# A change to a kernel

A Trainium2 kernel in raw Bass. Each change is traced through the code before it is run; then its result is given, and at the end why.

## The inputs

From the reference program:

~~~python
kernel_name = 'mk_gnn_preln_d4_gnn_r16_35f5d2'
~~~

The reference program's inputs, by name, type and shape:

~~~text
x: float32 [6250, 64]
src: int32 [200000]
dst: int32 [200000]
edge_weight1: float32 [200000, 1]
L1_gnn_W1: float32 [64, 32]
L1_gnn_a_src1: float32 [32]
L1_gnn_a_dst1: float32 [32]
L1_gnn_b1: float32 [32]
L1_gnn_W2: float32 [32, 64]
L1_gnn_a_src2: float32 [64]
L1_gnn_a_dst2: float32 [64]
L1_gnn_b2: float32 [64]
L2_gnn_weight: float32 [64, 64]
L2_gnn_att: float32 [128]
L2_gnn_bias: float32 [64]
L3_gnn_W1: float32 [129, 128]
L3_gnn_b1: float32 [128]
L3_gnn_W2: float32 [257, 64]
L3_gnn_b2: float32 [64]
~~~

## The kernel

This version passes the check below. Parts that the changes do not touch are left out, as marked.

~~~python
import concourse.bass as bass
from concourse import mybir
from contextlib import ExitStack
N = 6250
E = 200000
D = 64
BLK = 128
NB = -(-N // BLK)
NP = NB * BLK
CHUNKS = 7
CB = NB // CHUNKS
CW = CB * BLK
HALF = CW // 2
NH = 2 * CHUNKS
GRP = 7
NGRP = NB // GRP
TQ = -(-HALF // BLK)
LAP = TQ * BLK - HALF
WIN = 16
NWIN = NP // WIN
HT = 16
TILES = -(-E // (BLK * HT)) * HT
G = -(-TILES // BLK)
FULL = (E // BLK) // BLK
KEY = 64
A0 = 25
A1 = NB - A0
BQ = NWIN // 4
SUB = 8
SUBS = BLK // SUB
ST = 3
CAP = ST * BLK
PACK = 512
WS = 7
SS = 4
WH = HALF // WIN
UNIT = 0.25
LN_EPS = 1e-5
DEN_EPS = 1e-16
NORM_EPS = 1e-12
SLOPE = 0.2
# ... lines 42 to 45 left out
ALU = mybir.AluOpType
LINK = mybir.dt.uint8
ACT = mybir.ActivationFunctionType
AX = mybir.AxisListType
def gnn_kernel(nc, ap, out):
    ctx = ExitStack()
    with ctx:
        def sb(name, shape, dt):
            return ctx.enter_context(nc.sbuf_tensor("sb_" + name, shape, dt))
        def sem(name):
            return ctx.enter_context(nc.semaphore(name))
        counts = nc.dram_tensor("counts", (NH + 1, BLK, NB, HALF), fp16, kind="Internal").ap()
        linked = nc.dram_tensor("linked", (NP + HALF, NP), LINK, kind="Internal").ap()
        bounds_dram = nc.dram_tensor("bounds_dram", (2, NWIN), i32, kind="Internal").ap()
        records = nc.dram_tensor("records", (TILES * BLK + PACK, 2), fp32, kind="Internal").ap()
        starts_dram = nc.dram_tensor("starts_dram", (2 * NWIN,), i32, kind="Internal").ap()
        X = sb("X", [BLK, NB, D], fp32)
        ident = sb("ident", [BLK, BLK], fp32)
        ident16 = sb("ident16", [BLK, BLK], fp16)
        unit16 = sb("unit16", [BLK, BLK], fp16)
        unscale = sb("unscale", [D + 1, D + 1], fp32)
        zero16 = sb("zero16", [BLK, BLK], fp16)
        iota_f = sb("iota_f", [BLK, BLK], fp32)
        iota_b = sb("iota_b", [BLK, BLK], fp16)
        zero_b = sb("zero_b", [BLK, 4 * NB], bf16)
        ones = sb("ones", [BLK, BLK], fp32)
        fold = sb("fold", [BLK, D + 1], fp32)
        part = sb("part", [BLK, 1], fp32)
        out_deg = sb("out_deg", [BLK, NB], fp32)
        ea_sum = sb("ea_sum", [BLK, NB], fp32)
        deg = sb("deg", [BLK, NB], fp32)
        sub_rows = sb("sub_rows", [BLK, 2, SUBS], fp32)
        misfit = sb("misfit", [BLK, 4], fp32)
        ARENA = 184 * 1024
        arena = sb("arena", [BLK, ARENA // 4], fp32)
        def view(offset, shape, dt):
            size = 1 if dt == LINK else 2 if dt in (fp16, bf16) else 4
            for s in shape[1:]:
                size *= s
            words = -(-size // 4)
            assert offset % 4 == 0 and offset + 4 * words <= ARENA, (offset, shape)
            v = arena[0:shape[0], offset // 4:offset // 4 + words]
            if dt != fp32:
                v = v.bitcast(dt)
            if len(shape) == 3:
                v = v[:, 0:shape[1] * shape[2]].rearrange("p (a b) -> p a b", a=shape[1])
            if len(shape) == 4:
                v = v[:, 0:shape[1] * shape[2] * shape[3]].rearrange("p (a b c) -> p a b c", a=shape[1], b=shape[2])
            return v, offset + 4 * words
        psum = ctx.enter_context(nc.psum_tensor("psum", [BLK, 8, 512], fp32))
        def banks(first, count):
            return psum[:, first:first + count, :].rearrange("p k n -> p (k n)")
        SL = 4
        stage, o = view(0, [BLK, 2, NB * HALF], fp16)
# ... lines 100 to 209 left out
        def phase_end(eng, k):
            eng.drain().then_inc(phase_done, 1)
            eng.wait_ge(phase_done, 5 * k)
        def phase_reached(eng):
            eng.drain().then_inc(phase_done, 1)
        block = ctx.enter_context(nc.Block())
        halves16 = unit16[:].rearrange("p (t n) -> p t n", t=2)
        def part_at(i, q):
            return i * (2 * BLK - LAP) + BLK if q else i * (2 * BLK)
        def ap1(v):
            return v.rearrange("p o n -> p (o n)")
        CS = 4
        LS = 7
        HIN, o = view(0, [BLK, NB, D], fp32)
        AGG, o = view(o, [BLK, NB * (D + 1)], fp32)
        at = o
        H12, o = view(o, [BLK, NB, 2 * D], bf16)
        H3, o = view(o, [BLK, NB, D + 1], bf16)
        HF, _ = view(at, [BLK, NB * (D + 1)], fp32)
        cnt, at = view(o, [BLK, CS, GRP * CW], fp16)
# ... lines 230 to 232 left out
        at = o
        ROW2, o = view(o, [BLK, NP], fp32)
        junk, _ = view(at, [BLK, NP], fp16)
        US, _ = view(at, [BLK, NB, 2 * D], fp32)
        DE, _ = view(at - 4 * NP, [BLK, NB, 2], fp32)
        XC, at = view(at - 4 * NP, [BLK, NB, D], fp32)
        SQ, at = view(at, [BLK, NB, D], fp32)
        GI, _ = view(o + 2 * CW * 4, [BLK, NB, D], fp32)
        YE, o = view(o, [BLK, 5, CW], fp32)
        PW, o = view(o, [BLK, 4, CW], fp32)
        TA, o = view(o, [BLK, CW], fp32)
        TB, o = view(o, [BLK, CW], fp32)
        TD = YE[:, 0, :]
        DET = YE[0:2, 1, :]
        MA, MB = ROW1[:, CW:2 * CW], ROW1[:, 2 * CW:3 * CW]
# ... lines 248 to 255 left out
        low = sb("low", [BLK, 1], fp32)
# ... lines 257 to 259 left out
        row = {k: sb("row_" + k, [BLK, n], fp32) for k, n in
               (('L1_gnn_b1', 32), ('L1_gnn_b2', D), ('L2_gnn_bias', D), ('L3_gnn_b2', D), ('we2', D))}
# ... lines 262 to 281 left out
        cnt_in = [sem("cnt_in%d" % g) for g in range(NGRP)]
        cnt_free = sem("cnt_free")
# ... lines 284 to 287 left out
        agg_done = sem("agg_done")
        agg_kept = sem("agg_kept")
        agg_turned = sem("agg_turned")
# ... lines 291 to 303 left out
        TURN = 4
        ROWS = CHUNKS * NB
        def load_counts(sp, L):
            with sp.Fori(0, CHUNKS) as c:
                for g in range(NGRP):
                    before = g - CS if g >= CS else g - NGRP + (CS if g + CS < NGRP else 0)
                    sp.wait_ge(cnt_free, c * NGRP + (L * ROWS // GRP + CS + 1 + before))
                    to = cnt[:, g % CS, :].rearrange("p (a t d) -> p a t d", a=GRP, t=2)
                    for t in range(2):
                        sp.dma_start(to[:, :, t, :], counts[bass.ds(c * 2 + (t + 1), 1), :, g * GRP:(g + 1) * GRP, :].rearrange("o b a d -> b (o a) d")
                                     ).then_inc(cnt_in[g], 16)
        def slot(r, slots):
            return slots if r == NB - 1 else r % slots
        def counts_of(g, j):
            return cnt[:, g % CS, j * CW:(j + 1) * CW]
        @block.sync
        def _(sp):
# ... lines 321 to 372 left out
            with sp.If(fast == 1):
                with sp.Fori(0, NWIN // WS) as i:
                    for s in range(WS):
                        sp.wait_ge(rel_ready, i * WS + s + 1)
                        packed = sp.value_load(starts[0:1, bass.ds(i * 2 * WS + 2 * s, 1)], min_val=0, max_val=(TILES * BLK - CAP) * PACK)
                        for k in range(2):
                            first = packed // PACK + packed % PACK if k else packed // PACK
                            sp.dma_start(rec[:, s, k, :], records[bass.ds(first, CAP), :].rearrange("(p t) c -> p (t c)", p=BLK)).then_inc(rec_in[s], 16)
            with sp.If(fast == 0):
                with sp.Fori(0, NH) as h:
# ... lines 383 to 431 left out
        def _(pool):
# ... lines 433 to 453 left out
            def self_loops(h):
                pool.wait_ge(stage_full, h + 1)
                odd = h % 2
                for k in range(3):
                    blk_at = (h // 2) * CB + odd * 4 + k
                    at = stage[:, bass.ds(odd, 1), bass.ds(blk_at * HALF + odd * (BLK // 2) + k * BLK, BLK)]
                    nc.gpsimd.tensor_tensor(ap1(at), ap1(at), unit16[:], ALU.add)
                at = stage[:, bass.ds(odd, 1), bass.ds(((h // 2) * CB + 3) * HALF + 3 * BLK - odd * 3 * BLK, BLK // 2)]
                nc.gpsimd.tensor_tensor(ap1(at), ap1(at), ap1(halves16[:, bass.ds(odd, 1), :]), ALU.add)
                pool.drain().then_inc(stage_ready, 1)
            fast = pool.value_load(starts[0:1, 2 * NWIN:2 * NWIN + 1], min_val=0, max_val=1)
            with pool.If(fast == 1):
# ... lines 466 to 468 left out
                def keys_of(w, s, i, whole):
                    pool.wait_ge(rec_in[s], i * 128 + 32 * (whole + 1))
                    pool.wait_ge(keys_ready, w + 1)
                    both = rec[:, s, :, :].rearrange("p k (t c) -> p (k t) c", c=2)
                    nc.gpsimd.tensor_tensor(key_rel[:, s, :], both[:, :, 0], neg_key[:, bass.ds(w, 1)].broadcast_to([BLK, 2 * ST]), ALU.add)
                    nc.gpsimd.tensor_copy(src_rel[:, s, :], both[:, :, 1]).then_inc(rel_ready, 1)
                AHEAD = 6
# ... lines 476 to 491 left out
        def _(dve):
            def root(k):
                dve.drain().then_inc(root_in, 1)
                dve.wait_ge(root_out, k)
                nc.vector.reciprocal(stat[1][:], stat[1][:])
                dve.drain()
            def per_node(v, width=D):
                return v[:].unsqueeze(2).broadcast_to([BLK, NB, width])
            def per_feature(v, width=D):
                return v[:].unsqueeze(1).broadcast_to([BLK, NB, width])
            def layernorm_relu(k, XC=XC, SQ=SQ, HIN=HIN):
                nc.vector.tensor_reduce(stat[0][:], X[:], AX.X, ALU.add)
                dve.drain()
                nc.vector.tensor_scalar(stat[0][:], stat[0][:], 1.0 / D, None, ALU.mult)
                dve.drain()
                nc.vector.tensor_tensor(XC[:], X[:], per_node(stat[0]), ALU.subtract)
                dve.drain()
                nc.vector.tensor_tensor(SQ[:], XC[:], XC[:], ALU.mult)
                dve.drain()
                nc.vector.tensor_reduce(stat[2][:], SQ[:], AX.X, ALU.add)
                dve.drain()
                nc.vector.tensor_scalar(stat[2][:], stat[2][:], 1.0 / D, LN_EPS, ALU.mult, ALU.add)
                root(k)
                nc.vector.tensor_tensor(HIN[:], XC[:], per_node(stat[1]), ALU.mult)
                dve.drain()
                nc.vector.tensor_scalar(HIN[:], HIN[:], 0.0, None, ALU.max)
                dve.drain()
            def split_features(HIN=HIN, XC=XC, H12=H12, H3=H3):
                nc.vector.tensor_copy(H12[:, :, 0:D], HIN[:])
                nc.vector.memset(H3[:, :, D:D + 1], 1.0)
                dve.drain()
                nc.vector.tensor_tensor(XC[:], HIN[:], H12[:, :, 0:D], ALU.subtract)
                dve.drain()
                nc.vector.tensor_copy(H12[:, :, D:2 * D], XC[:])
                dve.drain()
                nc.vector.tensor_tensor(H3[:, :, 0:D], XC[:], H12[:, :, D:2 * D], ALU.subtract)
            def l0_features(HIN, XC, SQ, H12, H3):
                layernorm_relu(1, XC, SQ, HIN)
                nc.vector.tensor_copy(stat[2][:], out_deg[:])
                root(2)
                nc.vector.tensor_tensor(HIN[:], HIN[:], per_node(stat[1]), ALU.mult)
                dve.drain()
                split_features(HIN, XC, H12, H3)
            dve.wait_ge(iotas_done, 1)
            nc.vector.tensor_copy(iota_b[:], iota_f[:])
            nc.vector.tensor_scalar(ident[:], iota_f[:], part[:, 0:1], None, ALU.is_equal)
            dve.drain()
            nc.vector.tensor_copy(ident16[:], ident[:])
            nc.vector.tensor_scalar(unit16[:], ident[:], UNIT, None, ALU.mult)
            nc.vector.tensor_scalar(unscale[:], ident[0:D + 1, 0:D + 1], 1.0 / UNIT, None, ALU.mult)
            nc.vector.memset(fold[:], 0.0)
            dve.drain()
            nc.vector.tensor_tensor(fold[:, 0:D], ident[:, 0:D], ident[:, D:2 * D], ALU.add)
            dve.drain()
            nc.vector.tensor_scalar(fold[:, 0:D], fold[:, 0:D], 1.0 / UNIT, None, ALU.mult)
            nc.vector.tensor_scalar(sub_rows[:, 1, :], iota_f[:, 0:SUBS], float(SUB), None, ALU.mult)
            dve.drain()
            nc.vector.tensor_scalar(sub_rows[:, 0, :], sub_rows[:, 1, :], part[:, 0:1], 0.0, ALU.subtract, ALU.is_gt)
            dve.drain()
            nc.vector.tensor_scalar(sub_rows[:, 1, :], sub_rows[:, 1, :], part[:, 0:1], float(-SUB), ALU.subtract, ALU.is_gt)
            dve.drain()
            nc.vector.tensor_tensor(sub_rows[:, 1, :], sub_rows[:, 1, :], sub_rows[:, 0, :], ALU.subtract)
            dve.wait_ge(edges_in, 12 * 16)
            nc.vector.tensor_copy(raw[:, 3, :], dst_i[:])
            nc.vector.tensor_single_scalar(tmp_i[:], src_i[:], 7, ALU.arith_shift_right)
            dve.drain()
            nc.vector.tensor_copy(raw[:, 2, :], tmp_i[:])
            dve.drain()
# ... lines 560 to 563 left out
            dst3 = raw[:, 3, :].rearrange("p (g e) -> p g e", g=G)
            nc.vector.tensor_reduce(tile_lo[:], dst3, AX.X, ALU.min)
            nc.vector.tensor_reduce(tile_hi[:], dst3, AX.X, ALU.max)
            nc.vector.memset(hilo[:], 0.0)
            dve.drain()
# ... lines 569 to 708 left out
                                                    key_iota.rearrange("p a d -> p (a d)"), key_t[:, bass.ds(i * 2 + t, 1)],
                                                    neg_key[:, bass.ds(w, 1)], ALU.subtract, ALU.is_equal)
                            last = nc.vector.tensor_scalar(ap1(hot_src[:, bass.ds(v % SL, 1), t * BLK:(t + 1) * BLK]), iota_b[:],
                                                    srcb_t[:, bass.ds(i * 2 + t, 1)], None, ALU.is_equal)
                        last.then_inc(keys_ready, 1)
                        dve.reg_add(visits, visits, 1)
            phase_end(dve, 4)
            def count_sums(n):
                with dve.Fori(0, CHUNKS) as c:
                    dve.wait_ge(agg_turned, c + n)
                    dve.wait_ge(agg_done, c + (n + 1))
                    nc.vector.tensor_copy(TB[0:D + 1, :].rearrange("p (t d) -> p t d", t=2), psum[0:D + 1, 2:4, 0:HALF]).then_inc(agg_kept, 1)
            AGG3 = AGG[:, 0:NB * (D + 1)].rearrange("p (a f) -> p a f", a=NB)
            for (_, fo, _, a_both, a_rows, _, _, _) in att:
                nc.vector.tensor_scalar(a_rows[:], ones[0:fo, :], a_both[:, 0:1], None, ALU.mult)
            with dve.If(fast == 0):
                l0_features(HIN, XC, SQ, H12, H3)
            with dve.If(fast == 1):
                nc.vector.tensor_tensor(HIN[:], L12[:, :, 0:D], L12[:, :, D:2 * D], ALU.add)
                dve.drain()
                nc.vector.tensor_tensor(HIN[:], HIN[:], L3p[:, :, 0:D], ALU.add)
            phase_end(dve, 5)
            with dve.If(fast == 0):
                count_sums(0)
            phase_end(dve, 6)
            nc.vector.tensor_copy(deg[:], AGG3[:, :, D])
            nc.vector.tensor_tensor(XC[:], AGG3[:, :, 0:D], HIN[:], ALU.subtract)
            dve.drain()
            nc.vector.tensor_scalar(stat[2][:], deg[:], -1.0, 1.0, ALU.add, ALU.max)
            root(3)
            nc.vector.tensor_tensor(XC[:], XC[:], per_node(stat[1]), ALU.mult)
# ... lines 740 to 743 left out
            for l, (ki, fo, W, a_both, a_rows, _, _, _) in enumerate(att):
# ... lines 745 to 794 left out
                def exponent(r, c):
                    nc.vector.scalar_tensor_tensor(YE[:, slot(r, 4), :], ROW1[:, bass.ds(c * CW, CW)], sj8[:, r:r + 1],
                                                   ROW2[:, bass.ds(c * CW, CW)], ALU.add, ALU.max).then_inc(y_ready, 1)
                def chunk(c, last):
                    for r in range(NB):
                        if r + 2 < NB or not last:
                            if r >= 2 and r + 2 != NB - 1:
                                back = 2 if r + 2 < NB else 3
                                dve.wait_ge(p_ready, c * NB + (l * ROWS + r + 1 - back))
                            exponent((r + 2) % NB, c + (r + 2) // NB)
                        g, j = divmod(r, GRP)
                        if j == 0:
                            dve.wait_ge(cnt_in[g], c * 32 + 32 * ((1 + l) * CHUNKS + 1))
                        dve.wait_ge(e_ready, c * NB + (l * ROWS + r + 1))
                        if r < NB - 1:
                            dve.wait_ge(p_used, c * NB + (l * ROWS + (r if r < 3 else r + 1)))
                        nc.vector.scalar_tensor_tensor(PW[:, slot(r, 3), :], YE[:, slot(r, 4), :], 1.0, counts_of(g, j),
                                                       ALU.min, ALU.mult).then_inc(p_ready, 1)
                        if j == GRP - 1:
                            dve.drain().then_inc(cnt_free, 1)
                exponent(0, 0)
                exponent(1, 0)
# ... lines 817 to 821 left out
                XO = XC[:, :, 0:fo]
# ... lines 823 to 828 left out
                if l == 0:
                    nc.vector.tensor_tensor(XO, XO, per_feature(row['L1_gnn_b1'], fo), ALU.add)
                    dve.drain()
                    nc.vector.tensor_scalar(HIN[:, :, 0:fo], XO, 0.0, None, ALU.max)
                    dve.drain()
                if l == 1:
# ... lines 835 to 839 left out
                if l == 2:
# ... lines 841 to 846 left out
                    dve.wait_ge(root_out, 6)
                    nc.vector.tensor_scalar(stat[1][:], stat[1][:], NORM_EPS, None, ALU.max)
                    dve.drain()
                    nc.vector.reciprocal(stat[1][:], stat[1][:])
                    dve.drain()
                    nc.vector.tensor_tensor(XO, XO, per_node(stat[1]), ALU.mult)
                    dve.drain()
                    nc.vector.tensor_tensor(X[:], X[:], XO, ALU.add)
                    dve.drain()
                    layernorm_relu(7)
            split_features()
            phase_end(dve, 19)
            count_sums(4 * CHUNKS)
            phase_end(dve, 20)
            nc.vector.tensor_tensor(US[:, :, 0:D], HIN[:], per_node(deg), ALU.mult)
            nc.vector.tensor_copy(US[:, :, D:2 * D], AGG3[:, :, 0:D])
            nc.vector.tensor_copy(DE[:, :, 0], deg[:])
            nc.vector.tensor_copy(DE[:, :, 1], ea_sum[:])
            dve.drain().then_inc(mlp_copied, 1)
            def degrees_out(c):
                dve.wait_ge(mlp_turned, c + 1)
                nc.vector.tensor_copy(DET, banks(2, 2)[0:2, 0:CW]).then_inc(mlp_kept, 1)
            def dense_out(c):
                dve.wait_ge(mlp_out2, c + 1)
                both = banks(4, 2)[:, 0:CW].rearrange("p (a f) -> p a f", a=CB)
                nc.vector.tensor_copy(GI[:, bass.ds(c * CB, CB), :], both[:, :, 0:D])
                nc.vector.tensor_copy(HIN[:, bass.ds(c * CB, CB), :], both[:, :, D:2 * D])
                dve.drain().then_inc(mlp_stored, 1)
            degrees_out(0)
            with dve.Fori(0, CHUNKS - 1) as c:
                dve.wait_ge(mlp_out, c + 1)
                degrees_out(c + 1)
                dense_out(c)
            dense_out(CHUNKS - 1)
            split_features()
            phase_end(dve, 21)
            count_sums(5 * CHUNKS)
            phase_end(dve, 22)
            nc.vector.tensor_tensor(GI[:], GI[:], per_feature(row['L3_gnn_b2']), ALU.add)
            nc.vector.tensor_copy(XC[:], per_feature(row['we2']))
            dve.drain()
            nc.vector.tensor_tensor(GI[:], GI[:], per_node(deg), ALU.mult)
            nc.vector.tensor_tensor(XC[:], XC[:], per_node(ea_sum), ALU.mult)
            dve.drain()
            nc.vector.tensor_tensor(GI[:], GI[:], AGG3[:, :, 0:D], ALU.add)
            dve.drain()
            nc.vector.tensor_tensor(GI[:], GI[:], XC[:], ALU.add)
            dve.drain()
            nc.vector.tensor_scalar(GI[:], GI[:], 0.0, None, ALU.max)
            dve.drain()
            nc.vector.tensor_reduce(stat[0][:], GI[:], AX.X, ALU.max)
            dve.drain()
            nc.vector.tensor_tensor(GI[:], GI[:], per_node(stat[0]), ALU.subtract)
            dve.drain().then_inc(root_in, 1)
            dve.wait_ge(root_out, 8)
            nc.vector.tensor_reduce(stat[2][:], SQ[:], AX.X, ALU.add)
            dve.drain().then_inc(root_in, 1)
            dve.wait_ge(root_out, 9)
            nc.vector.tensor_tensor(GI[:], GI[:], per_node(stat[1]), ALU.subtract)
            dve.drain()
            nc.vector.tensor_tensor(X[:], X[:], GI[:], ALU.add)
            phase_end(dve, 23)
        @block.tensor
        def _(pe):
# ... lines 911 to 955 left out
                def chunk_back():
                    for b in range(CB):
                        to = psum[:, 6, b * (D + 1):(b + 1) * (D + 1)]
                        nc.tensor.matmul(to, LA[:, b * BLK:(b + 1) * BLK], fold[:], start=True, stop=False)
                        last = nc.tensor.matmul(to, LB[0:D + 1, b * BLK:(b + 1) * BLK], unscale[:], start=False, stop=True)
                    last.then_inc(chunk_turned, 1)
# ... lines 962 to 1002 left out
            with pe.If(fast == 0):
# ... lines 1004 to 1009 left out
                def turn(slot, at, r, n):
                    pe.wait_ge(turned_kept, n + 1)
                    for j in range(GRP):
                        last = nc.tensor.matmul(banks(4, 2)[:, j * BLK:(j + 1) * BLK],
                                                ap1(stage[:, bass.ds(slot, 1), bass.ds((r * GRP + j) * HALF + at, BLK)]),
                                                ident16[:], start=True, stop=True)
                    last.then_inc(turned, 1)
                with pe.Fori(0, NH) as h:
                    with pe.Fori(0, 2) as pair:
                        for odd in range(2):
                            q = pair * 2 + odd
                            with pe.Fori(0, GRP) as r:
# ... lines 1022 to 1025 left out
                                buf = (q + r) % 2
                                def bank(k, n0, n1, buf=buf):
                                    return ap1(psum[:, bass.ds(buf * 2 + k, 1), n0:n1])
                                for k in range(2):
# ... lines 1030 to 1053 left out
            phase_end(pe, 4)
            def count_sums(L, kept):
                def turn_back():
                    for b in range(CB):
                        to = psum[:, 4, b * (D + 1):(b + 1) * (D + 1)]
                        nc.tensor.matmul(to, TA[:, b * BLK:(b + 1) * BLK], fold[:], start=True, stop=False)
                        last = nc.tensor.matmul(to, TB[0:D + 1, b * BLK:(b + 1) * BLK], unscale[:], start=False, stop=True)
                    last.then_inc(agg_turned, 1)
                def chunk(c, first):
                    for g in range(NGRP):
                        pe.wait_ge(cnt_in[g], c * 32 + 32 * (L * CHUNKS + 1))
                        for j in range(GRP):
                            r = g * GRP + j
                            for k, part_of in enumerate((H12[:, r, :], H3[:, r, :])):
                                for t in range(2):
                                    to = psum[:, 2 * k + t, 0:HALF] if k == 0 else psum[0:D + 1, 2 * k + t, 0:HALF]
                                    last = nc.tensor.matmul(to, part_of, counts_of(g, j)[:, t * HALF:(t + 1) * HALF],
                                                            start=(r == 0), stop=(r == NB - 1))
                        if g < NGRP - 1:
                            last.then_inc(cnt_free, 1)
                        if g == 0 and not first:
                            turn_back()
                    last.then_inc(agg_done, 1)
                    pe.wait_ge(agg_kept, c * 2 + (kept + 2))
                    pe.sem_inc(cnt_free, 1)
                chunk(0, True)
                with pe.Fori(1, CHUNKS) as c:
                    chunk(c, False)
                turn_back()
            phase_end(pe, 5)
            with pe.If(fast == 0):
                count_sums(0, 0)
            phase_end(pe, 6)
            for l, (ki, fo, W, a_both, a_rows, _, _, _) in enumerate(att):
                n = l * CHUNKS + 1
                def turn_input(c):
                    pe.wait_ge(input_placed, c * 2 + (2 * n - 1))
                    for b in range(CB):
                        last = nc.tensor.matmul(banks(0, 2)[0:ki, b * BLK:(b + 1) * BLK], TA[:, b * ki:(b + 1) * ki], ident[:],
                                                start=True, stop=True)
                    last.then_inc(input_turned, 1)
                def features(c):
                    pe.wait_ge(input_placed, c * 2 + 2 * n)
                    for b in range(CB):
                        nc.tensor.matmul(psum[:, 2, b * fo:(b + 1) * fo], TB[0:ki, b * BLK:(b + 1) * BLK], W[:], start=True, stop=True)
                    for t in range(2):
                        last = nc.tensor.matmul(psum[0:fo, 3 + t, 0:HALF], W[:], TB[0:ki, t * HALF:(t + 1) * HALF], start=True, stop=True)
                    last.then_inc(feats_done, 1)
                def scores(c):
                    pe.wait_ge(feats_kept, c * 2 + 2 * n)
                    pe.wait_ge(scores_kept, c + n)
                    for t in range(2):
                        nc.tensor.matmul(psum[:, 5 + t, 0:HALF], a_rows[:], YE[0:fo, 0, t * HALF:(t + 1) * HALF], start=True, stop=True)
                    for b in range(CB):
                        last = nc.tensor.matmul(psum[:, 7, 2 * b:2 * b + 2], YE[0:fo, 0, b * BLK:(b + 1) * BLK], a_both[:], start=True, stop=True)
                    last.then_inc(scores_done, 1)
                if l == 0:
                    pe.sem_inc(scores_kept, 1)
                turn_input(0)
                with pe.Fori(0, CHUNKS - 1) as c:
# ... lines 1114 to 1131 left out
                if l == 0:
                    pe.sem_inc(p_used, 3)
                def turn_back():
                    for b in range(CB):
                        last = nc.tensor.matmul(psum[:, 4, b * (fo + 1):(b + 1) * (fo + 1)], TA[0:fo + 1, b * BLK:(b + 1) * BLK],
                                                ident[0:fo + 1, 0:fo + 1], start=True, stop=True)
                    last.then_inc(agg_turned, 1)
                def chunk(c, first):
                    for r in range(NB):
                        pe.wait_ge(p_ready, c * NB + (l * ROWS + r + 1))
                        for t in range(2):
                            last = nc.tensor.matmul(psum[0:fo + 1, t, 0:HALF], HF[:, r * (fo + 1):(r + 1) * (fo + 1)],
                                                    PW[:, slot(r, 3), t * HALF:(t + 1) * HALF], start=(r == 0), stop=(r == NB - 1))
                        last.then_inc(p_used, 1)
                        if r == TURN and not first:
                            turn_back()
                    pe.drain().then_inc(agg_done, 1)
                    pe.wait_ge(agg_kept, c + (2 * CHUNKS + l * CHUNKS + 1))
                chunk(0, True)
                with pe.Fori(1, CHUNKS) as c:
                    chunk(c, False)
                turn_back()
                phase_end(pe, 10 + 4 * l)
            phase_end(pe, 19)
            count_sums(4, CHUNKS * 5)
            phase_end(pe, 20)
            pe.sem_inc(mlp_stored, 1)
            def turn_input(c):
                pe.wait_ge(mlp_copied, c + 2)
                for b in range(CB):
                    nc.tensor.transpose(banks(0, 2)[:, b * BLK:(b + 1) * BLK], MA[:, b * BLK:(b + 1) * BLK], ident[:])
                    last = nc.tensor.transpose(banks(2, 2)[0:2, b * BLK:(b + 1) * BLK], TD[:, b * 2:b * 2 + 2], ident[:])
                last.then_inc(mlp_turned, 1)
            def first_layer(c):
                pe.wait_ge(mlp_kept, c * 2 + 2)
                pe.wait_ge(mlp_stored, c + 1)
                for b in range(CB):
                    to = banks(4, 2)[:, b * BLK:(b + 1) * BLK]
                    nc.tensor.matmul(to, TB[:, b * BLK:(b + 1) * BLK], W3a[:], start=True, stop=False)
                    last = nc.tensor.matmul(to, DET[:, b * BLK:(b + 1) * BLK], W3b[:], start=False, stop=True)
                last.then_inc(mlp_out, 1)
            def second_layer(c):
                pe.wait_ge(mlp_relu, c + 1)
                for b in range(CB):
                    last = nc.tensor.transpose(banks(6, 2)[:, b * BLK:(b + 1) * BLK], TA[:, b * BLK:(b + 1) * BLK], ident[:])
                last.then_inc(mlp_turned2, 1)
                pe.wait_ge(mlp_kept2, c + 1)
                for b in range(CB):
                    last = nc.tensor.matmul(banks(4, 2)[:, b * BLK:(b + 1) * BLK], MB[:, b * BLK:(b + 1) * BLK],
                                            W4[:].rearrange("k t f -> k (t f)"), start=True, stop=True)
                last.then_inc(mlp_out2, 1)
            turn_input(0)
            with pe.Fori(0, CHUNKS - 1) as c:
                first_layer(c)
                turn_input(c + 1)
                second_layer(c)
            first_layer(CHUNKS - 1)
            second_layer(CHUNKS - 1)
            phase_end(pe, 21)
            count_sums(5, CHUNKS * 7)
            phase_end(pe, 22)
            phase_end(pe, 23)
        @block.scalar
        def _(act):
            def root(k):
                act.wait_ge(root_in, k)
                nc.scalar.activation(stat[1][:], stat[2][:], ACT.Sqrt).then_inc(root_out, 1)
            phase_end(act, 1)
            with act.Fori(0, G) as g:
                nc.scalar.copy(grp[:], raw[:, :, bass.ds(g * BLK, BLK)]).then_inc(group_copied, 1)
                act.wait_ge(group_turned, g + 1)
                nc.scalar.copy(et[:, :, bass.ds(g * BLK, BLK)], psum[:, 0, :].rearrange("p (k n) -> p k n", k=4)).then_inc(group_kept, 1)
                nc.scalar.copy(ea_rest[:, bass.ds(g * BLK, BLK)], psum[:, 1, 0:BLK]).then_inc(group_kept, 1)
            phase_end(act, 2)
            phase_end(act, 3)
            PIECE_AT = (3, 8, 11, 15, 18)
            PIECE = NB // 4 * HALF
            fast = act.value_load(starts[0:1, 2 * NWIN:2 * NWIN + 1], min_val=0, max_val=1)
            with act.If(fast == 1):
                root(1)
                root(2)
                act.wait_ge(l0_ready, 1)
                act.sem_inc(counts_stored, 80)
                for q in range(2):
                    act.sem_inc(linked_stored[q], 16)
                def half_sums(odd, h):
                    act.wait_ge(half_summed, h + 1)
                    nc.scalar.copy(LA[:, odd * HALF:(odd + 1) * HALF], psum[:, 6, 0:HALF])
                    nc.scalar.copy(LB[0:D + 1, odd * HALF:(odd + 1) * HALF], psum[0:D + 1, 7, 0:HALF]).then_inc(half_out, 1)
                def chunk_sums(c):
                    act.wait_ge(chunk_turned, c + 1)
                    wide = CB * (D + 1)
                    to = LAGG[:, bass.ds(c * wide, wide)] if not isinstance(c, int) else LAGG[:, c * wide:(c + 1) * wide]
                    nc.scalar.copy(to, psum[:, 6, 0:wide]).then_inc(chunk_out, 1)
                def keep_part(k, n):
                    act.wait_ge(turn_done, n + (SS + 1))
                    r = k % GRP
                    nc.scalar.activation(linked_sb[:, k // GRP % 2, r * CW:(r + 1) * CW], banks(4, 2)[:, 0:CW], ACT.Sign).then_inc(turned_kept, 1)
                def store_linked(k, h):
                    pair, q = divmod(k // GRP, 2)
                    act.drain()
                    if q == 1:
                        act.wait_ge(linked_stored[0], (h * 2 + pair) * 16 + 32)
                    act.dma_start(linked[bass.ds(h * HALF + part_at(pair, q), BLK), :], linked_sb[:, q, :]).then_inc(linked_stored[q], 16)
                def store_piece(slot, p, h):
                    n0, n1 = p * PIECE, (p + 1) * PIECE if p < 4 else NB * HALF
                    act.dma_start(counts[bass.ds(h, 1)].rearrange("o b a d -> b (o a d)")[:, n0:n1], stage[:, slot, n0:n1]).then_inc(counts_stored, 16)
                with act.Fori(0, CHUNKS) as c:
                    for odd in range(2):
# ... lines 1241 to 1268 left out
                for k in range(WH):
                    if k % GRP == 0:
                        act.wait_ge(linked_stored[k // GRP % 2], (NH * 2 + k // GRP // 2 + 1) * 16)
                    keep_part(k, NWIN + k)
                    if k % GRP == GRP - 1:
# ... lines 1274 to 1279 left out
            with act.If(fast == 0):
                act.sem_inc(stage_free, 2)
                act.sem_inc(linked_free, 6)
                with act.Fori(0, NH) as h:
                    act.wait_ge(stage_free, h + 1)
                    with act.Fori(0, 4) as q:
                        act.wait_ge(linked_free, h * 4 + q + 1)
                        with act.Fori(0, GRP) as r:
                            w = h * 28 + q * 7 + r
                            act.wait_ge(window_done, w + 1)
                            buf = (q + r) % 2
                            to = ap1(stage[:, bass.ds(h % 2, 1), :]).rearrange("p (a d) -> p a d", a=NB)
                            to = to[:, :, bass.ds((q * 7 + r) * WIN, WIN)]
                            nc.scalar.activation(to[:, 0:A0, :], ap1(psum[:, bass.ds(buf * 2, 1), 0:A0 * WIN]).rearrange("p (a d) -> p a d", a=A0),
                                                     ACT.Copy, scale=UNIT)
                            nc.scalar.activation(to[:, A0:NB, :], ap1(psum[:, bass.ds(buf * 2 + 1, 1), 0:A1 * WIN]).rearrange("p (a d) -> p a d", a=A1),
                                                     ACT.Copy, scale=UNIT
                                           ).then_inc(window_free, 1)
                            act.wait_ge(turned, w + 1)
                            nc.scalar.activation(ap1(linked_sb[:, bass.ds(q % 2, 1), bass.ds(r * CW, CW)]), banks(4, 2)[:, 0:CW],
                                                 ACT.Sign).then_inc(turned_kept, 1)
                        act.drain().then_inc(linked_full, 1)
                    act.drain().then_inc(stage_full, 1)
                with act.Fori(0, 4) as q:
                    act.wait_ge(linked_free, NH * 4 + q + 1)
                    with act.Fori(0, GRP) as r:
                        act.wait_ge(turned, NWIN + q * 7 + r + 1)
                        nc.scalar.activation(ap1(linked_sb[:, bass.ds(q % 2, 1), bass.ds(r * CW, CW)]), banks(4, 2)[:, 0:CW],
                                             ACT.Sign).then_inc(turned_kept, 1)
                    act.drain().then_inc(linked_full, 1)
            phase_end(act, 4)
            def count_sums(n):
                def parts_out(c):
                    act.wait_ge(agg_done, c + (n + 1))
                    nc.scalar.copy(TA[:].rearrange("p (t d) -> p t d", t=2), psum[:, 0:2, 0:HALF]).then_inc(agg_kept, 1)
                def sums_out(c):
                    act.wait_ge(agg_turned, c + (n + 1))
                    nc.scalar.copy(AGG[:, bass.ds(c * CB * (D + 1), CB * (D + 1))], psum[:, 4, 0:CB * (D + 1)])
                parts_out(0)
                with act.Fori(0, CHUNKS - 1) as c:
                    sums_out(c)
                    parts_out(c + 1)
                sums_out(CHUNKS - 1)
            with act.If(fast == 0):
                root(1)
                root(2)
            with act.If(fast == 1):
                nc.scalar.copy(AGG[:], LAGG[:, CB * (D + 1):(CHUNKS + 1) * CB * (D + 1)])
            phase_end(act, 5)
            with act.If(fast == 0):
                count_sums(0)
            phase_end(act, 6)
            root(3)
            root(4)
            for l, (ki, fo, W, a_both, a_rows, _, _, _) in enumerate(att):
                act.wait_ge(input_ready, l + 1)
                n = l * CHUNKS + 1
                def place_input(c):
                    nc.scalar.copy(TA[:, 0:CB * ki].rearrange("p (a f) -> p a f", a=CB), HIN[:, bass.ds(c * CB, CB), 0:ki]).then_inc(input_placed, 1)
                def turned_out(c):
                    act.wait_ge(input_turned, c + n)
                    nc.scalar.copy(TB[0:ki, :], banks(0, 2)[0:ki, 0:CW]).then_inc(input_placed, 1)
                def features_out(c):
                    act.wait_ge(feats_done, c + n)
                    nc.scalar.copy(YE[0:fo, 0, :].rearrange("p (t d) -> p t d", t=2), psum[0:fo, 3:5, 0:HALF]).then_inc(feats_kept, 1)
                place_input(0)
                turned_out(0)
# ... lines 1347 to 1362 left out
                def sums_out(c):
                    act.wait_ge(agg_turned, c + (CHUNKS + l * CHUNKS + 1))
                    nc.scalar.copy(AGG[:, bass.ds(c * CB * (fo + 1), CB * (fo + 1))], psum[:, 4, 0:CB * (fo + 1)])
                def parts_out(c):
                    act.wait_ge(agg_done, c + (CHUNKS + l * CHUNKS + 1))
                    nc.scalar.copy(TA[0:fo + 1, :].rearrange("p (t d) -> p t d", t=2), psum[0:fo + 1, 0:2, 0:HALF]).then_inc(agg_kept, 1)
                def chunk(c, first):
                    for r in range(NB):
                        act.wait_ge(y_ready, c * NB + (l * ROWS + r + 1))
                        y = YE[:, slot(r, 4), :]
                        nc.scalar.activation(y, y, ACT.Exp, bias=sj2[:, r:r + 1]).then_inc(e_ready, 1)
                        if r == 1 and not first:
                            parts_out(c - 1)
                        if r == TURN + 4 and not first:
                            sums_out(c - 1)
                chunk(0, True)
                with act.Fori(1, CHUNKS) as c:
                    chunk(c, False)
                parts_out(CHUNKS - 1)
                sums_out(CHUNKS - 1)
                phase_end(act, 10 + 4 * l)
                if l == 1:
                    root(5)
                if l == 2:
                    root(6)
                    root(7)
            phase_end(act, 19)
            count_sums(CHUNKS * 4)
            phase_end(act, 20)
            act.wait_ge(mlp_copied, 1)
            def place_dense(c):
                nc.scalar.copy(TD[:, 0:2 * CB].rearrange("p (a f) -> p a f", a=CB), DE[:, bass.ds(c * CB, CB), :])
                nc.scalar.copy(MA.rearrange("p (a f) -> p a f", a=CB), US[:, bass.ds(c * CB, CB), :]).then_inc(mlp_copied, 1)
            def turned_in(c):
                act.wait_ge(mlp_turned, c + 1)
                nc.scalar.copy(TB[:], banks(0, 2)[:, 0:CW]).then_inc(mlp_kept, 1)
            def relu_out(c):
                act.wait_ge(mlp_out, c + 1)
                nc.scalar.activation(TA[:], banks(4, 2)[:, 0:CW], ACT.Relu).then_inc(mlp_relu, 1)
            def turned_mid(c):
                act.wait_ge(mlp_turned2, c + 1)
                nc.scalar.copy(MB, banks(6, 2)[:, 0:CW]).then_inc(mlp_kept2, 1)
            place_dense(0)
            turned_in(0)
            with act.Fori(0, CHUNKS - 1) as c:
                place_dense(c + 1)
                relu_out(c)
                turned_in(c + 1)
                turned_mid(c)
            relu_out(CHUNKS - 1)
            turned_mid(CHUNKS - 1)
            phase_end(act, 21)
            count_sums(CHUNKS * 5)
            phase_end(act, 22)
            act.wait_ge(root_in, 8)
            nc.scalar.activation(SQ[:], GI[:], ACT.Exp).then_inc(root_out, 1)
            act.wait_ge(root_in, 9)
            nc.scalar.activation(stat[1][:], stat[2][:], ACT.Ln).then_inc(root_out, 1)
            phase_end(act, 23)
_INS = ['x', 'src', 'dst', 'edge_weight1', 'L1_gnn_W1', 'L1_gnn_a_src1', 'L1_gnn_a_dst1', 'L1_gnn_b1', 'L1_gnn_W2',
        'L1_gnn_a_src2', 'L1_gnn_a_dst2', 'L1_gnn_b2', 'L2_gnn_weight', 'L2_gnn_att', 'L2_gnn_bias', 'L3_gnn_W1',
        'L3_gnn_b1', 'L3_gnn_W2', 'L3_gnn_b2']
def kernel(**inputs):
    import numpy as _np
    import concourse.bacc as _bacc
    from concourse import mybir as _mybir
    from concourse.bass_utils import run_bass_kernel_spmd as _run
    nc = _bacc.Bacc("TRN2", target_bir_lowering=False, num_devices=1)
    arrays, aps = {}, {}
    for name in _INS:
        a = _np.ascontiguousarray(inputs[name])
        arrays["in_" + name] = a
        aps[name] = nc.dram_tensor("in_" + name, a.shape, _mybir.dt.from_np(a.dtype), kind="ExternalInput").ap()
    out = nc.dram_tensor("out_0", (N, D), _mybir.dt.from_np(_np.dtype("float32")), kind="ExternalOutput").ap()
# ... lines 1437 to 1440 left out
~~~

## The check

Each version is built for the chip and then run in the instruction-level simulator with its race detector on. The run must end, and the outputs must be finite and agree with the reference within bounds. A version can fail by a data race, a semaphore race, a deadlock, NaN or inf, wrong values, a read of memory that it has not written, or a refusal by the build. The simulator fills memory that was never written with NaN and refuses most reads of bytes that still belong to an earlier tile. The race detector takes semaphore waits and drains, with what follows from them, as order. Queue order serves between TensorE's matmuls and transposes, except in the row-tile case below; on another engine it does not order a compute instruction's write after an earlier compute instruction's read, whatever the distance. It also counts as data races, when nothing orders them, two engines on one PSUM bank and 32-partition quadrant, reads included; two matmuls from different row tiles of one tiling mode into one bank and quadrant; and two Pool instructions in which different Q7 cores both read or both write the same 16 partitions, the cores being counted from each operand's start partition. A wait on an engine's compute instruction covers its earlier compute instructions. Most reads of SBUF or PSUM bytes last written under another tensor's name are refused, padding included.

## Change 1, to the kernel above

~~~diff
--- before.py
+++ after.py
@@ -718,7 +718,13 @@
                     dve.wait_ge(agg_turned, c + n)
                     dve.wait_ge(agg_done, c + (n + 1))
                     nc.vector.tensor_copy(TB[0:D + 1, :].rearrange("p (t d) -> p t d", t=2), psum[0:D + 1, 2:4, 0:HALF]).then_inc(agg_kept, 1)
+            def feature_sums(n):
+                with dve.Fori(0, CHUNKS) as c:
+                    dve.wait_ge(agg_turned, c + n)
+                    dve.wait_ge(agg_done, c + (n + 1))
+                    nc.vector.tensor_copy(TB[:, 0:HALF], psum[:, 2, 0:HALF]).then_inc(agg_kept, 1)
             AGG3 = AGG[:, 0:NB * (D + 1)].rearrange("p (a f) -> p a f", a=NB)
+            AGGD = AGG[:, 0:NB * D].rearrange("p (a f) -> p a f", a=NB)
             for (_, fo, _, a_both, a_rows, _, _, _) in att:
                 nc.vector.tensor_scalar(a_rows[:], ones[0:fo, :], a_both[:, 0:1], None, ALU.mult)
             with dve.If(fast == 0):
@@ -856,10 +862,10 @@
                     layernorm_relu(7)
             split_features()
             phase_end(dve, 19)
-            count_sums(4 * CHUNKS)
+            feature_sums(4 * CHUNKS)
             phase_end(dve, 20)
             nc.vector.tensor_tensor(US[:, :, 0:D], HIN[:], per_node(deg), ALU.mult)
-            nc.vector.tensor_copy(US[:, :, D:2 * D], AGG3[:, :, 0:D])
+            nc.vector.tensor_copy(US[:, :, D:2 * D], AGGD)
             nc.vector.tensor_copy(DE[:, :, 0], deg[:])
             nc.vector.tensor_copy(DE[:, :, 1], ea_sum[:])
             dve.drain().then_inc(mlp_copied, 1)
@@ -880,7 +886,7 @@
             dense_out(CHUNKS - 1)
             split_features()
             phase_end(dve, 21)
-            count_sums(5 * CHUNKS)
+            feature_sums(5 * CHUNKS)
             phase_end(dve, 22)
             nc.vector.tensor_tensor(GI[:], GI[:], per_feature(row['L3_gnn_b2']), ALU.add)
             nc.vector.tensor_copy(XC[:], per_feature(row['we2']))
@@ -888,7 +894,7 @@
             nc.vector.tensor_tensor(GI[:], GI[:], per_node(deg), ALU.mult)
             nc.vector.tensor_tensor(XC[:], XC[:], per_node(ea_sum), ALU.mult)
             dve.drain()
-            nc.vector.tensor_tensor(GI[:], GI[:], AGG3[:, :, 0:D], ALU.add)
+            nc.vector.tensor_tensor(GI[:], GI[:], AGGD, ALU.add)
             dve.drain()
             nc.vector.tensor_tensor(GI[:], GI[:], XC[:], ALU.add)
             dve.drain()
@@ -1080,6 +1086,40 @@
                 with pe.Fori(1, CHUNKS) as c:
                     chunk(c, False)
                 turn_back()
+            def feature_sums(L, kept):
+                low, high = (0, D), (D, 2 * D)
+                def turn_back():
+                    for b in range(CB):
+                        to = psum[:, 4, b * D:(b + 1) * D]
+                        nc.tensor.matmul(to, TA[:, b * BLK:(b + 1) * BLK], fold[:, 0:D], start=True, stop=False)
+                        for t, (p0, p1) in enumerate((low, high)):
+                            n0, n1 = max(b * BLK, t * HALF), min((b + 1) * BLK, (t + 1) * HALF)
+                            if n0 < n1:
+                                last = nc.tensor.matmul(psum[n0 - b * BLK:n1 - b * BLK, 4, b * D:(b + 1) * D], TB[p0:p1, n0 - t * HALF:n1 - t * HALF],
+                                                        fold[p0:p1, 0:D], start=False, stop=True)
+                    last.then_inc(agg_turned, 1)
+                def chunk(c, first):
+                    for g in range(NGRP):
+                        pe.wait_ge(cnt_in[g], c * 32 + 32 * (L * CHUNKS + 1))
+                        for j in range(GRP):
+                            r = g * GRP + j
+                            for t in range(2):
+                                nc.tensor.matmul(psum[:, t, 0:HALF], H12[:, r, :], counts_of(g, j)[:, t * HALF:(t + 1) * HALF],
+                                                 start=(r == 0), stop=(r == NB - 1))
+                            for t, (p0, p1) in enumerate((low, high)):
+                                last = nc.tensor.matmul(psum[p0:p1, 2, 0:HALF], H3[:, r, 0:D], counts_of(g, j)[:, t * HALF:(t + 1) * HALF],
+                                                        start=(r == 0), stop=(r == NB - 1))
+                        if g < NGRP - 1:
+                            last.then_inc(cnt_free, 1)
+                        if g == 0 and not first:
+                            turn_back()
+                    last.then_inc(agg_done, 1)
+                    pe.wait_ge(agg_kept, c * 2 + (kept + 2))
+                    pe.sem_inc(cnt_free, 1)
+                chunk(0, True)
+                with pe.Fori(1, CHUNKS) as c:
+                    chunk(c, False)
+                turn_back()
             phase_end(pe, 5)
             with pe.If(fast == 0):
                 count_sums(0, 0)
@@ -1153,7 +1193,7 @@
                 turn_back()
                 phase_end(pe, 10 + 4 * l)
             phase_end(pe, 19)
-            count_sums(4, CHUNKS * 5)
+            feature_sums(4, CHUNKS * 5)
             phase_end(pe, 20)
             pe.sem_inc(mlp_stored, 1)
             def turn_input(c):
@@ -1188,7 +1228,7 @@
             first_layer(CHUNKS - 1)
             second_layer(CHUNKS - 1)
             phase_end(pe, 21)
-            count_sums(5, CHUNKS * 7)
+            feature_sums(5, CHUNKS * 7)
             phase_end(pe, 22)
             phase_end(pe, 23)
         @block.scalar
@@ -1308,13 +1348,13 @@
                                              ACT.Sign).then_inc(turned_kept, 1)
                     act.drain().then_inc(linked_full, 1)
             phase_end(act, 4)
-            def count_sums(n):
+            def count_sums(n, width=D + 1):
                 def parts_out(c):
                     act.wait_ge(agg_done, c + (n + 1))
                     nc.scalar.copy(TA[:].rearrange("p (t d) -> p t d", t=2), psum[:, 0:2, 0:HALF]).then_inc(agg_kept, 1)
                 def sums_out(c):
                     act.wait_ge(agg_turned, c + (n + 1))
-                    nc.scalar.copy(AGG[:, bass.ds(c * CB * (D + 1), CB * (D + 1))], psum[:, 4, 0:CB * (D + 1)])
+                    nc.scalar.copy(AGG[:, bass.ds(c * CB * width, CB * width)], psum[:, 4, 0:CB * width])
                 parts_out(0)
                 with act.Fori(0, CHUNKS - 1) as c:
                     sums_out(c)
@@ -1387,7 +1427,7 @@
                     root(6)
                     root(7)
             phase_end(act, 19)
-            count_sums(CHUNKS * 4)
+            count_sums(CHUNKS * 4, D)
             phase_end(act, 20)
             act.wait_ge(mlp_copied, 1)
             def place_dense(c):
@@ -1412,7 +1452,7 @@
             relu_out(CHUNKS - 1)
             turned_mid(CHUNKS - 1)
             phase_end(act, 21)
-            count_sums(CHUNKS * 5)
+            count_sums(CHUNKS * 5, D)
             phase_end(act, 22)
             act.wait_ge(root_in, 8)
             nc.scalar.activation(SQ[:], GI[:], ACT.Exp).then_inc(root_out, 1)
~~~

### Trace

1. The hunks, in order.
- VectorE: new `feature_sums(n)` copies `psum[:, 2, 0:HALF]` to `TB[:, 0:HALF]`, with the waits and increment of `count_sums`; new view `AGGD` of `AGG`, row width D.
- VectorE: phases 19 to 22 call `feature_sums`; `US` and `GI` read `AGGD`.
- TensorE: new `feature_sums(L, kept)`. `chunk` writes banks 0, 1 and both partition halves of bank 2; `turn_back` writes bank 4 from `TA` and from `TB[p0:p1]`. Called for L = 4 and 5.
- ScalarE: `count_sums` gains `width`; the two late calls pass D.

2. Constants: NB = 49, CB = 7, CW = 896, HALF = 448, D = 64, NGRP = 7.

3. Semaphores. Are the counts unchanged? The new `chunk` increments `cnt_free` six times by matmul and once by `pe.sem_inc`, `agg_done` once and `agg_turned` once per `turn_back`, as before. With L = 4, kept = 35, the wait `agg_kept >= c * 2 + 37` is 37 at c = 0, 43 at c = 3, 49 at c = 6. Before it lie 14 increments from layer 0 and 21 from the attention layers, 35 in all. ScalarE and VectorE add one each per chunk, so 37 needs both. The next call has kept = 49, which matches. VectorE with n = 28 waits `agg_turned >= c + 28` and `agg_done >= c + 29`. In `turn_back`, `last` is set for every b, since every block overlaps at least one half. No wait loses its increment.

4. Bank 2 in `chunk`. Can two open groups in one bank clear each other's bits? The outputs are `psum[0:64, 2, 0:HALF]` and `psum[64:128, 2, 0:HALF]`, each with `start=(r == 0)`. The Trainium skill, page "PSUM — Partial Sum Buffer", states that a starting matmul clears bits only over the quadrants it writes, and that groups in different quadrants of a bank are independent. The first group owns quadrants 0 and 1, the second 2 and 3. Both read `H3[:, r, 0:D]` and counts from partition 0 with K = 128, so they differ in column tile only. 448 fp32 columns fit a bank. The two groups stand.

5. VectorE's copy. It reads all 128 partitions of bank 2 after `agg_done`, which hangs on the last matmul of the chunk; both halves were written. The next chunk's r = 0 writes follow `pe.wait_ge(agg_kept, ...)`. The overwrite of `TB` waits `agg_turned >= c + n`, raised by the `turn_back` that read the previous chunk. `TB[0:64]` then holds nodes 0 to 447 of the chunk and `TB[64:128]` nodes 448 to 895.

6. Indices of `turn_back`, by hand.
- b = 0: t = 0 gives n0 = 0, n1 = 128: `TB[0:64, 0:128]`, `fold[0:64]`, output `psum[0:128, 4, 0:64]`. t = 1 gives 448 and 128, skipped.
- b = 2: `TB[0:64, 256:384]` into columns 128:192.
- b = 3: t = 0 gives 384 to 448: `TB[0:64, 384:448]` into `psum[0:64, 4, 192:256]`. t = 1 gives 448 to 512: `TB[64:128, 0:64]` into `psum[64:128, 4, 192:256]`.
- b = 4: t = 1 gives 512 to 640: `TB[64:128, 64:192]`, `fold[64:128]`, output `psum[0:128, 4, 256:320]`.
- b = 6: `TB[64:128, 320:448]` into columns 384:448.
All slices are in bounds and written.

7. Values. `fold[:, 0:D]` is `ident[:, 0:D] + ident[:, D:2*D]` times 1/UNIT, so each 64-row half is a scaled identity and serves in place of `unscale`. Each `start=True` matmul writes all 128 partitions of its own columns and sets their bits; the follow-ups add. The next b clears the bank's bits after block b has closed, and leaves its data. The sums come out right when the matmuls execute in order.

8. Operand positions. The Trainium skill, page "TensorE: Matmul & The Clock Gate", states that the row of a tile comes from the start partition of both operands and the column from the output's start partition, at multiples of 32. `TB[p0:p1]` and `fold[p0:p1]` start together at 0 or 64, and outputs start at 0 or 64. Nothing here invites a refusal.

9. Row tiles on bank 4. Do two matmuls from different row tiles of one tiling mode write one bank and quadrant without order? By step 6:
- b = 0 to 2, t = 0: K = 64, M = 128, row tile 0, bank 4, quadrants 0 to 3.
- b = 4 to 6, t = 1: K = 64, M = 128, row tile 64, bank 4, quadrants 0 to 3.
- b = 3: K = 64, M = 64, row tile 0 into quadrants 0 and 1, row tile 64 into quadrants 2 and 3. This pair shares no quadrant.
The first two sets have the same shape, so the same tiling mode, and different row tiles. The columns differ (128:192 against 256:320), but the rule is by bank and quadrant. The Trainium skill, page "PSUM — Partial Sum Buffer", states that different row tiles may not access one bank at once and that software has to synchronise them. In the old `turn_back` all operands started at partition 0, so this pair is new.

10. What lies between the b = 2 and b = 4 follow-ups? The two `start=True` matmuls with K = 128 and the b = 3 pair. There is no `wait_ge`, no `pe.drain()` and no increment inside the loop; the only one is `last.then_inc(agg_turned, 1)` after it. The full-array matmuls in between may keep the two apart in time, but the check takes queue order between TensorE instructions except across row tiles, and names only waits and drains otherwise. Whether order carries through an intervening full-array matmul, the Trainium skill does not say. On the printed lines the pair is unordered. It first occurs at L = 4, c = 1, after g = 0, and on every schedule.

11. ScalarE and the readers. `sums_out` reads `psum[:, 4, 0:448]`, all written, after `agg_turned`, into `AGG[:, c*448:(c+1)*448]`; c = 6 ends at 3136 = NB·D, the extent of `AGGD`. The next `turn_back` follows the `agg_kept` wait, whose ScalarE increment comes from `parts_out(c + 1)`, issued after `sums_out(c)`; a wait on that instruction covers the earlier one. `AGGD` is read after `phase_end` 20 and 22. `deg` was copied after phase 6 and is not taken from `AGG` again.

12. Names. The tuple `low` is local to TensorE's `feature_sums` and leaves the tensor `low` untouched. `AGGD` is a view of `arena`, with no new space.

13. Weighing. Semaphores, bounds, accumulation bits and values hold. The one fault is the pair in steps 9 and 10: row tile 0 and row tile 64 of the K = 64, M = 128 mode write bank 4 in all four quadrants with queue order only. The forecast is a data race at the first new `turn_back`. A pass would need the K = 128 matmuls between them to count as order.

Verdict before the run: it fails with a data race (chance of passing: 30 in 100).

### Result

The version failed with a data race.

~~~text
PsumBankConflict: PSUM bank conflict (core 0): PE WRITE(psum) and the earlier PE WRITE(psum) both use PSUM bank 4, partitions 0-31, and nothing orders them: the earlier instruction is PE instruction #13137 and engine PE is only synchronized with PE instructions through #13103. PSUM collision: two Tensor Engine matmuls from different row tiles (stationary operands at SBUF partitions 0 and 64, tiling mode 64x128) write the same PSUM bank quadrant (partitions 0-127 and 0-127) without ordering. The PE array runs different row tiles of one tiling mode concurrently; on trn2 this is NRT error 1004 (PSUM_COLLISION) at 4 or more fp32 columns per matmul and silently wrong sums at 1-2 columns.
Prior Instruction I-11054 :  PE Matmult out=[dt.float32@psum_set+2176:[[4096, 128], [1, 64]]] in=[dt.float32@sb_fold_set:[[65, 64], [1, 64]], dt.float32@sb_arena_set+45354:[[47104, 64], [1, 128]]] start_tensor_calc=False stop_tensor_calc=True tile_size=(64, 128) tile_position=(0, 0) 
Current Instruction I-11059 :  PE Matmult out=[dt.float32@psum_set+2304:[[4096, 128], [1, 64]]] in=[dt.float32@sb_fold_set+4160:[[65, 64], [1, 64]], dt.float32@sb_arena_set+3059818:[[47104, 64], [1, 128]]] start_tensor_calc=False stop_tensor_calc=True tile_size=(64, 128) tile_position=(64, 0) 
~~~

## Trying a fix

Steps 9 and 10 found this fault. Offset 2176 is bank 4 column 128, the b = 2 follow-up at row tile 0; 2304 is column 256, b = 4 at row tile 64. Both run in mode 64x128, and the matmuls between them supply no order.

~~~diff
--- before.py
+++ after.py
@@ -1091,4 +1091,6 @@
                 def turn_back():
                     for b in range(CB):
+                        if b == CB // 2 + 1:
+                            pe.drain()
                         to = psum[:, 4, b * D:(b + 1) * D]
                         nc.tensor.matmul(to, TA[:, b * BLK:(b + 1) * BLK], fold[:, 0:D], start=True, stop=False)
~~~

The drain before b = 4 completes every row-tile-0 write to bank 4 before the first row-tile-64 write of mode 64x128. The b = 3 pair uses separate quadrants, and the agg_kept wait separates one turn_back from the next. No count or space changes. The risks are that a drain without a semaphore is not taken as order on TensorE, or that a later fault was hidden; both look small. Chance of passing: 85 in 100.

The patched version passed the check.

The run confirms that one bare `pe.drain()` on TensorE orders the two row tiles; the patched version was not run on a chip. The patch cures the fault. With it, b = 4 starts only when all earlier TensorE work is done. The b = 2 and b = 3, t = 1 writes still share quadrants 2 and 3 on queue order, but in different tiling modes, which the check accepts.

## Why change 1 failed

The deciding rule is in the check's text and in the page named in step 9: two row tiles of one tiling mode may not write one bank and quadrant unordered, and software has to supply the order. The older `turn_back` read every operand from partition 0, so queue order served. On trn2 such writes are reported as error 1004 at 4 or more fp32 columns; these have 64. Whether the two K = 128 matmuls between keep this pair apart on a chip was not run.

The trace in hindsight. Steps 9 and 10 decided it, and both hold. The four matmuls that step 10 lists match the gap from I-11054 to I-11059.

The first result settles the doubt of steps 10 and 13: the check does not carry order through the intervening K = 128 matmuls.

The patched version keeps the two groups in bank 2 of step 4 unchanged, and it passed, as step 4 expected. Step 3's "14 increments from layer 0" is printed only for `fast == 0`; for `fast == 1` it rested on left-out lines.

To carry over. When a change makes matmuls read operands from a partition other than 0 with K below 128, list tile size, row position, bank and quadrants for every matmul into that bank. Two of one tile size at different row positions that share a quadrant of the bank need a wait or drain between them, even with disjoint columns and other matmuls in between.
